# A change to a kernel

A Trainium2 kernel in raw Bass. Each change is traced through the code before it is run; then its result is given, and at the end why.

## The inputs

From the reference program:

~~~python
kernel_name = 'mk_adaln_d1_jaxref_r8_ed7e6e'
~~~

The reference program's inputs, by name, type and shape:

~~~text
L0_attn_x: float32 [16, 512, 128]
L0_attn_norm_g: float32 [128]
L0_attn_norm_b: float32 [128]
L0_attn_f_Win: float32 [512, 128]
L0_attn_f_convw: float32 [256, 1, 4]
L0_attn_f_convb: float32 [256]
L0_attn_f_Wx: float32 [40, 256]
L0_attn_f_Wdt: float32 [256, 8]
L0_attn_f_bdt: float32 [256]
L0_attn_f_Alog: float32 [256, 16]
L0_attn_f_D: float32 [256]
L0_attn_f_Wout: float32 [128, 256]
L0_attn_b_Win: float32 [512, 128]
L0_attn_b_convw: float32 [256, 1, 4]
L0_attn_b_convb: float32 [256]
L0_attn_b_Wx: float32 [40, 256]
L0_attn_b_Wdt: float32 [256, 8]
L0_attn_b_bdt: float32 [256]
L0_attn_b_Alog: float32 [256, 16]
L0_attn_b_D: float32 [256]
L0_attn_b_Wout: float32 [128, 256]
L0_ffn_gate_w: float32 [128, 8]
L0_ffn_ew1: float32 [8, 128, 256]
L0_ffn_ew2: float32 [8, 128, 256]
L0_ffn_ew3: float32 [8, 256, 128]
L0_ffn_sw1: float32 [128, 256]
L0_ffn_sw2: float32 [128, 256]
L0_ffn_sw3: float32 [256, 128]
L0_c: float32 [16, 128]
L0_wmod: float32 [128, 768]
~~~

## The kernel

This version passes the check below. Parts that the changes do not touch are left out, as marked.

~~~python
import concourse.bass as bass
from concourse import mybir
from contextlib import ExitStack
NB, T, D = 16, 512, 128
P = 128
NT = T // P
E = 2 * D
NH = E // P
N = 16
R = 8
TAPS = 4
NX = 8
NE = NX + 1
HID = 2 * D
EPS = 1e-5
STEPS = 2 * N
PAD = TAPS - 1
KINDS = 6
U, XD, DT, Z = 0, 2, 3, 5
PREP = 7
PIECES = 1 + 2 * PREP + NH
POSTB, PROJ, H2T, GATE, DOWN = 0, 2, 3, 4, 5
PREP_SLOT = (19, 0)
# ... lines 24 to 29 stand in the diff
DOWN_SLOTS = [slot for slot in range(10, 31) if slot not in (12, 13, 23)]
def piece(d, kind, half=0):
    return 1 + PREP * d + kind + half
def xn_piece(b):
    return 0 if isinstance(b, int) and b == 0 else PIECES * b - NH
def post_piece(b, half):
    no_xn = 1 if isinstance(b, int) and b == NB - 1 else 0
    return PIECES * b + PIECES - 1 + half - no_xn
def up_at(slot):
    return UP_SLOTS.index(slot) if slot in UP_SLOTS else None
def down_at(slot):
    return divmod(DOWN_SLOTS.index(slot), 2) if slot in DOWN_SLOTS else None
ORDER = [NX] + list(range(NX))
def adaln_mamba_moe(nc, t, out):
# ... lines 44 to 46 left out
    with ctx:
# ... lines 48 to 51 left out
        def sem(name):
            return ctx.enter_context(nc.semaphore(name))
        ident = sb("ident", [P, P])
        iota8 = sb("iota8", [P, NX])
        wdt_nat = [sb(f"wdt_nat{d}", [P, NH, R]) for d in range(2)]
        convw = [sb(f"convw{d}", [P, NH, TAPS]) for d in range(2)]
        convb = [sb(f"convb{d}", [P, NH]) for d in range(2)]
        bdt = [sb(f"bdt{d}", [P, NH]) for d in range(2)]
        skip = [sb(f"skip{d}", [P, NH]) for d in range(2)]
        alog = [sb(f"alog{d}", [P, NH, N]) for d in range(2)]
        aneg = [sb(f"aneg{d}", [P, NH, N]) for d in range(2)]
        wcT = [sb(f"wcT{d}", [D, NH, TAPS, P]) for d in range(2)]
        wzT = [sb(f"wzT{d}", [D, NH, P]) for d in range(2)]
        wxT = [sb(f"wxT{d}", [P, NH, R + 2 * N]) for d in range(2)]
        wdtT = [sb(f"wdtT{d}", [R, NH, P]) for d in range(2)]
        wout_both = sb("woutT", [P, 2, NH, D])
        woutT = [wout_both[:, d, :, :] for d in range(2)]
        norm = sb("norm", [P, 2])
# ... lines 70 to 72 left out
        w3 = sb("w3", [P, NE, 2, D])
# ... lines 74 to 76 left out
        cT = sb("cT", [D, NB])
        gsgn = sb("gsgn", [NB, 2, D])
        gabs = sb("gabs", [NB, 2, D])
        modA = sb("modA", [P, 3, D])
# ... lines 81 to 91 left out
        z1 = sb("z1", [P, NT, D])
        xn = sb("xn", [P, NT, D])
        xnT = sb("xnT", [D, T + 2 * PAD])
# ... lines 95 to 97 left out
        diag = sb("diag", [P, 2, NH, P])
        th = sb("th", [P, 4, T])
        u = [sb(f"u{d}", [P, NH, T]) for d in range(2)]
        zs = [sb(f"zs{d}", [P, NH, T]) for d in range(2)]
        xd = sb("xd", [R + 2 * N, T])
        xb = sb("xb", [P, NH, T])
        ab = sb("ab", [P, NH, T])
        dt_ = [sb(f"dt{d}", [P, NH, T]) for d in range(2)]
        v = [sb(f"v{d}", [P, NH, T]) for d in range(2)]
        bb = sb("bb", [P, 2, 2, T])
        bt = sb("bt", [P, 2, NH, T])
# ... lines 109 to 122 left out
        win_tap = [part(bt[:, :, :, :], P, d * NH * TAPS * D, [NH, TAPS, D]) for d in range(2)]
        win_nat = [part(g_[:, :, :, :], P, d * 4 * D, [4, D]) for d in range(2)]
        wx_nat = [part(g_[:, :, :, :], R + 2 * N, 8 * D + d * E, [E]) for d in range(2)]
        wout_nat = [part(g_[:, :, :, :], D, 12 * D + d * E, [E]) for d in range(2)]
        wmod = part(acc[0][:, :, :, :], D, 0, [KINDS * D])
        mod = part(acc[1][:, :, :, :], NB, 0, [KINDS, D])
# ... lines 129 to 153 left out
        psA = ps("psA", [P, NH * T])
        psY = ps("psY", [P, NT * E])
        psP = ps("psP", [P, T])
        F0 = ps("F0", [P, T])
        F1 = ps("F1", [P, T])
# ... lines 159 to 179 stand in the diff
        h1_s = sem("h1_s")
        hx_s = sem("hx_s")
        hxK_s = sem("hxK_s")
        wg_s = sem("wg_s")
        pP_full = sem("pP_full")
        pP_free = sem("pP_free")
        xh_s = sem("xh_s")
        th_s = sem("th_s")
        sp_s = sem("sp_s")
        dt_s = sem("dt_s")
        v_s = sem("v_s")
        brow_out = sem("brow_out")
        bb_in = [sem(f"bb_in{k}") for k in range(2)]
        cb_in = [sem(f"cb_in{k}") for k in range(2)]
        bt_s = sem("bt_s")
# ... lines 195 to 213 left out
        act_s = sem("act_s")
        facc_s = sem("facc_s")
        gw_s = sem("gw_s")
        wts_s = sem("wts_s")
        o_s = sem("o_s")
# ... lines 219 to 225 stand in the diff
        def wait(eng, s, value):
            if not (isinstance(value, int) and value <= 0):
                eng.wait_ge(s, value)
        def passes(eng, body):
            body(0, True, False, False)
            body(1, True, True, False)
            for b in range(2, NB - 1):
                body(b, True, True, False)
            body(NB - 1, True, True, True)
            body(NB, False, True, True)
# ... lines 236 to 242 stand in the diff
                for d in range(2):
# ... lines 244 to 260 stand in the diff
                    (w2[:, 0:NX, :], t["ew2"].rearrange("e d h -> d e h")),
                    (w3[:, 0:NX, :, :], t["ew3"].rearrange("e (k p) d -> p e k d", p=P)),
                    (w1[:, NX, :], t["sw1"]),
# ... lines 264 to 278 stand in the diff
                sp.wait_ge(pP_free, PIECES * b + piece(d, XD) + 1)
                sp.dma_start(bc_dram[d], xd[R:R + 2 * N, :]).then_inc(brow_out, 16)
            def rows_in(b, d, pair):
                used = 2 * (N * b + N * d // 2 + pair - 1)
                if pair == 0:
                    sp.wait_ge(brow_out, 16 * (2 * b + d + 1))
                wait(sp, bt_s, used)
                src = bc_dram[d, 2 * pair:2 * pair + 2, :].rearrange("n t -> (n t)").unsqueeze(0)
                sp.dma_start(bb[:, pair % 2, :, :].rearrange("p n t -> p (n t)"), src.broadcast_to([P, 2 * T]))\
                    .then_inc(bb_in[pair % 2], 16)
                wait(sp, g_s, 2 * used)
# ... lines 290 to 296 stand in the diff
            def body(b, scan, ffn, last):
                for slot in range(STEPS):
                    if scan and slot == PREP_SLOT[1] + XD_AT + 1:
                        rows_out(b, 1)
                    if scan and not last and slot == PREP_SLOT[0] + XD_AT + 1:
                        rows_out(b + 1, 0)
                    if slot % 2 == 0:
                        step = slot + 4
                        if scan and step < STEPS:
# ... lines 306 to 310 left out
                    if scan and slot == X2_SLOT:
                        wait(sp, wg_s, b)
                        row = mod_dram[bass.ds(b, 1), 2 * D:3 * D].broadcast_to([P, D])
                        sp.dma_start(modG[:, :], row).then_inc(modG_in, 16)
                    if slot == 0 and not (isinstance(b, int) and b < 2):
                        store(b - 2)
            def early(b, scan, ffn, last):
                if ffn:
                    fb = b - 1
                    wait(sp, o_s, 2 * fb)
                    row = mod_dram[bass.ds(fb, 1), 5 * D:6 * D].broadcast_to([P, D])
                    sp.dma_start(modF[:, :], row).then_inc(modF_in, 16)
# ... lines 323 to 335 left out
        def _(pool):
# ... lines 337 to 349 left out
            def bmul(step, d, n):
                wait(pool, h_s, NH * (step - 1))
                if n == 0:
                    pool.wait_ge(v_s, bmul.unit)
                if n % 2 == 0:
                    pool.wait_ge(bb_in[n // 2 % 2], 64 * bmul.unit + 16 * (n // 4) - 48)
                g.tensor_tensor(bt[:, n % 2, :, :], v[d][:, :, :],
                                bb[:, n // 2 % 2, n % 2, :].unsqueeze(1).broadcast_to([P, NH, T]),
                                ALU.mult).then_inc(bt_s, 1)
# ... lines 359 to 365 left out
            def norms(b, slot):
                if slot == RSTD_SLOT:
                    if isinstance(b, int) and b == 0:
                        pool.wait_ge(const_ok, CONSTS)
                    pool.wait_ge(lnA, 16 * b + 8)
                    wait(pool, zA, 8 * b)
                    moments(stat, rstd, rstdA, 8 * b)
                if slot == H1_SLOT:
                    pool.wait_ge(zA, 8 * b + 4)
                    pool.wait_ge(modA_in, 16 * b + 16)
                    wait(pool, pP_full, xn_piece(b - 1) + 1)
                    g.tensor_tensor(xn[:, :, :], z1[:, :, :], over_tiles(modA[:, 1, :]), ALU.mult).then_inc(h1_s, 1)
                    pool.wait_ge(h1_s, 2 * b + 1)
                    g.tensor_tensor(z1[:, :, :], xn[:, :, :], over_tiles(modA[:, 0, :]), ALU.add).then_inc(h1_s, 1)
                if slot == HX_SLOT:
                    wait(pool, hxK_s, b)
                    g.tensor_tensor(hx[:, :, :], z1[:, :, :], over_tiles(modA[:, 2, :]), ALU.mult).then_inc(hx_s, 1)
                if slot == HX_SLOT + 2:
                    pool.wait_ge(hx_s, 2 * b + 1)
                    g.tensor_tensor(hx[:, :, :], hx[:, :, :], x[:, :, :], ALU.add).then_inc(hx_s, 1)
                if slot == RSTD2_SLOT:
                    pool.wait_ge(lnA, 16 * b + 16)
                    moments(stat, rstd, rstdA, 8 * b + 4)
# ... lines 389 to 414 left out
            def ffn_side(fb, slot):
                if slot == GATE_SLOT + 2:
                    pool.wait_ge(ge_s, fb + 1)
                    g.tensor_tensor(gs[:, :], ge[:, :], ones[:, :], ALU.add).then_inc(gw_s, 1)
# ... lines 419 to 432 left out
            def gated_weights(b):
                pool.wait_ge(modG_in, 16 * b + 16)
                wait(pool, F2_full, (DOWN + NE) * (b - 1) + PROJ + 1)
                g.tensor_tensor(wg[:, :, :, :].rearrange("p a k d -> p (a k) d"),
                                wout_both[:, :, :, :].rearrange("p a k d -> p (a k) d"),
                                over_tiles(modG[:, :]), ALU.mult).then_inc(wg_s, 1)
            def side(b, slot, prep_b, prep_f, post_f):
                if post_f and slot == WG_SLOT:
                    gated_weights(b)
                if prep_f is not None:
                    norms(prep_f, slot)
                    if slot == PREP_SLOT[0] + DT_AT + 3:
                        make_dt(prep_f, 0)
                    if slot == PREP_SLOT[0] + V_AT:
                        make_v(prep_f, 0)
                if prep_b and slot == PREP_SLOT[1] + DT_AT + 3:
# ... lines 449 to 458 stand in the diff
                        nxt = slot + 1
                        if nxt < STEPS:
                            bmul.unit = 2 * b + 1 + nxt // N
                            bmul(STEPS * b + nxt, nxt // N, nxt % N)
                        elif not last:
                            bmul.unit = 2 * b + 3
                            bmul(STEPS * b + nxt, 0, 0)
                    if slot == 0 and not (isinstance(b, int) and b < 2):
                        output(b - 2)
                    if scan:
                        side(b, slot, True, None if last else b + 1, True)
                    if ffn:
                        ffn_side(b - 1, slot)
            passes(pool, body)
            output(NB - 1)
# ... lines 474 to 500 stand in the diff
                for half in range(NH):
                    wait(act_e, g_s, NH * (step - 1) + half + 1)
                    s.activation(psA[:, half * T:half * T + T], dt_[d][:, half, :], ACT.Exp,
                                 scale=aneg[d][:, half, n:n + 1]).then_inc(a_s, 1)
            def keep_y(b, d):
                act_e.wait_ge(y_s, STEPS * b + N * (d + 1))
                wait(act_e, F2_full, (DOWN + NE) * (b - 1) + PROJ + 1)
                for half in range(NH):
                    s.activation(yg[d][:, half, :], psY[:, half * T:half * T + T], ACT.Copy).then_inc(acc_s, 1)
            def take(b, pos):
                act_e.wait_ge(pP_full, PIECES * b + pos + 1)
            def silu(b, d, kind, half):
                at = (0 if kind == U else 2) + half
                take(b, piece(d, kind, half))
                if kind == U:
                    s.activation(psP[:, :], psP[:, :], ACT.Identity, scale=0.5,
                                 bias=convb[d][:, half:half + 1]).then_inc(xh_s, 1)
                    act_e.wait_ge(xh_s, 4 * b + 2 * d + half + 1)
                s.activation(th[:, at, :], psP[:, :], ACT.Tanh).then_inc(th_s, 1)
            def prep(b, d, k):
                if k - U_AT in (1, 4):
                    silu(b, d, U, (k - U_AT) // 3)
                if k == XD_AT:
                    take(b, piece(d, XD))
                    wait(act_e, brow_out, 16 * (2 * b + d))
                    s.activation(xd[:, :], psP[0:R + 2 * N, :], ACT.Copy).then_inc(pP_free, 1)
                if k - DT_AT in (0, 1):
# ... lines 528 to 530 left out
                    wait(act_e, dt_s, 2 * b + d)
                    s.activation(ab[:, half, :], psP[:, :], ACT.Abs, bias=bdt[d][:, half:half + 1]).then_inc(sp_s, 1)
                    s.activation(xb[:, half, :], psP[:, :], ACT.Relu,
                                 bias=bdt[d][:, half:half + 1]).then_inc(pP_free, 1)
# ... lines 535 to 538 left out
            def ln1p(b, d):
                act_e.wait_ge(sp_s, 5 * (2 * b + d) + 4)
                s.activation(ab[:, :, :], ab[:, :, :], ACT.Ln, bias=1.0).then_inc(sp_s, 1)
                s.preload_act_table(ACT.Exp)
            def normalize(dst, x_, stat_, rstd_, sig):
                for i in range(NT):
                    s.activation(dst[:, i, :], x_[:, i, :], ACT.Identity, scale=rstd_[:, i:i + 1],
                                 bias=stat_[:, i, 4:5]).then_inc(sig, 1)
            def norms(b, slot):
                if slot == Z1_SLOT:
                    act_e.wait_ge(rstdA, 8 * b + 4)
                    wait(act_e, hx_s, 2 * b)
                    normalize(z1, x, stat, rstd, zA)
                if slot == XNORM_SLOT:
                    act_e.wait_ge(rstdA, 8 * b + 8)
                    normalize(xn, z1, stat, rstd, zA)
            def side(b, slot, prep_b, prep_f):
                if prep_f is not None:
                    norms(prep_f, slot)
                    if slot == XN_SLOT:
                        act_e.wait_ge(pP_full, xn_piece(prep_f) + 1)
                        s.activation(xnT[:, PAD:PAD + T], psP[:, :], ACT.Identity, scale=norm[:, 0:1],
                                     bias=norm[:, 1:2]).then_inc(pP_free, 1)
                    prep(prep_f, 0, slot - PREP_SLOT[0])
                if prep_b:
                    prep(b, 1, slot - PREP_SLOT[1])
            def expert_turns(fb, k):
                if k is not None:
                    at = 2 * NE * fb + k
                    act_e.wait_ge(F0_full, at + 1)
                    wait(act_e, pf_s, at - 1)
                    s.activation(tf[:, k % 2, :], F0[:, :], ACT.Tanh, scale=0.5).then_inc(tf_s, 1)
                    act_e.wait_ge(F1_full, at + 1)
                    wait(act_e, act_s, at - 2)
                    s.activation(gf[:, k % 3, :], F1[:, :], ACT.Copy).then_inc(F1_free, 1)
            def ffn_side(fb, slot):
                if slot == LN3_SLOT + 1:
                    act_e.wait_ge(rstdF_s, 4 * fb + 4)
                    wait(act_e, F2_full, (DOWN + NE) * fb)
                    normalize(zF, x2, statF, rstdF, zF_s)
                if slot == H2T_SLOT:
                    act_e.wait_ge(F2_full, (DOWN + NE) * fb + H2T + 1)
                    act_e.wait_ge(modF_in, 32 * fb + 32)
                    s.activation(h2T[:, :], F2[:, :], ACT.Identity, scale=modC[:, 1:2], bias=modC[:, 0:1])\
                        .then_inc(F2_free, 1)
                if slot == GATE_SLOT + 1:
                    act_e.wait_ge(gate_s, GATES * fb + GATE_D)
                    s.activation(ge[:, :], gd[:, :], ACT.Exp).then_inc(ge_s, 1)
                if down_at(slot) == (0, 1):
# ... lines 588 to 599 stand in the diff
                    if slot == 0 and ffn:
                        keep_y(b - 1, 1)
                    if slot == N and scan:
                        keep_y(b, 0)
                    if ffn:
                        expert_turns(b - 1, up_at(slot - 1))
                    if scan and nxt < STEPS:
                        exps(STEPS * b + nxt, b, nxt // N, nxt % N)
                    elif scan and not last:
# ... lines 609 to 611 left out
                    if scan and slot == PREP_SLOT[1] + LN1P_AT:
                        ln1p(b, 1)
                    if scan:
                        if slot == X2_SLOT + 2:
                            wait(act_e, F2_free, (DOWN + 1) * (b - 1) + PROJ + 1)
                            act_e.wait_ge(hx_s, 2 * b + 2)
                            s.activation(hxK[:, :, :], hx[:, :, :], ACT.Copy).then_inc(hxK_s, 1)
                    if ffn:
# ... lines 620 to 625 stand in the diff
            w = nc.vector
            w.memset(xnT[:, 0:PAD], 0.0).then_inc(const_ok, 1)
# ... lines 628 to 660 stand in the diff
                for half in range(NH):
                    dve.wait_ge(a_s, NH * step + half + 1)
                    ah = psA[:, half * T:half * T + T][:, order]
                    w.tensor_tensor_scan(ah, ah, bt[:, n % 2, half, :][:, order], 0.0, ALU.mult, ALU.add)\
                        .then_inc(h_s, 1)
            def read_out(step, b, d, n, half):
# ... lines 667 to 671 left out
                w.tensor_tensor(g_[:, n % 2, half, :], psA[:, half * T:half * T + T], cb[:, n // 2 % 2, n % 2, :],
                                ALU.mult).then_inc(g_s, 1)
# ... lines 674 to 680 left out
            def norms(b, slot):
                if slot == STAT_SLOT:
                    dve.wait_ge(x_in, 16 * b + 16)
                    wait(dve, rstdA, 8 * b)
                    statistics(x, st, stat, lnA, 16 * b)
                if slot == STAT2_SLOT:
                    dve.wait_ge(h1_s, 2 * b + 2)
                    statistics(z1, st, stat, lnA, 16 * b + 8)
            def silu(b, d, kind, half):
                at = (0 if kind == U else 2) + half
                dve.wait_ge(th_s, 8 * b + 4 * d + at + 1)
# ... lines 692 to 695 left out
                dst = (u if kind == U else zs)[d][:, half, :]
# ... lines 697 to 748 left out
            def expert_sum(fb, slot):
                down = down_at(slot)
                if down and down[0] and down[1]:
# ... lines 752 to 757 left out
                    for i in range(NT):
                        w.scalar_tensor_tensor(facc[:, i, :], F2[:, i * D:i * D + D],
                                               wts[:, i, ORDER[e]:ORDER[e] + 1], facc[:, i, :],
                                               ALU.mult, ALU.add).then_inc(facc_s, 1)
# ... lines 762 to 776 left out
                if slot == GATE_SLOT + 3:
                    gate_weights(fb)
            def side(b, slot, prep_b, prep_f, post_f):
                if prep_f is not None:
                    norms(prep_f, slot)
# ... lines 782 to 789 stand in the diff
                    step = STEPS * b + slot
# ... lines 791 to 796 stand in the diff
                        read_out(step, b, slot // N, slot % N, 1)
                    if scan_:
                        side(b, slot, True, None if last else b + 1, True)
                    if ffn:
                        ffn_side(b - 1, slot)
# ... lines 802 to 804 left out
            passes(dve, body)
        @block.tensor
        def _(pe):
            m = nc.tensor
            pe.wait_ge(ident_ok, 2)
# ... lines 810 to 838 stand in the diff
                for half in range(NH):
                    pe.wait_ge(g_s, NH * step + half + 1)
                    for i in range(NT):
                        last = m.matmul(psY[:, half * T + i * P:half * T + i * P + P],
                                        g_[:, n % 2, half, i * P:i * P + P], ident[:, :], is_transpose=True,
                                        start=(n == 0 and i == 0), stop=(n == N - 1),
                                        skip_group_check=True)
                last.then_inc(y_s, 1)
            def prep(b, d, k):
                def open_piece(kind, half=0):
                    wait(pe, pP_free, PIECES * b + piece(d, kind, half))
                if k - U_AT in (0, 1, 3, 4):
# ... lines 851 to 853 left out
                    for j in (2, 3) if late else (0, 1):
                        lo = j if d == 0 else 2 * PAD - j
                        last = m.matmul(psP[:, :], wcT[d][:, half, j, :], xnT[:, lo:lo + T],
                                        start=(j == 0), stop=(j == TAPS - 1))
                    if late:
                        last.then_inc(pP_full, 1)
                    return
                if k == XD_AT:
                    open_piece(XD)
                    for half in range(NH):
                        last = m.matmul(psP[0:R + 2 * N, :], wxT[d][:, half, :], u[d][:, half, :],
                                        start=(half == 0), stop=(half == NH - 1))
                    last.then_inc(pP_full, 1)
                if k - DT_AT in (0, 1):
                    open_piece(DT, k - DT_AT)
                    m.matmul(psP[:, :], wdtT[d][:, k - DT_AT, :], xd[0:R, :], start=True, stop=True).then_inc(pP_full, 1)
# ... lines 870 to 873 left out
            def skip_and_turn(bank, d, half):
                m.matmul(bank[:, :], diag[:, d, half, :], u[d][:, half, :], start=True, stop=False)
                for i in range(NT):
                    last = m.matmul(bank[:, i * P:i * P + P], acc[d][:, half, i, :], ident[:, :],
                                    start=False, stop=(i == NT - 1))
                return last
            def side(b, slot, prep_b, prep_f, post_f):
                if post_f and slot in (POST_F_SLOT, POST_F_SLOT + 1):
                    half = slot - POST_F_SLOT
                    pe.wait_ge(acc_s, 4 * b + 2)
                    wait(pe, pP_free, post_piece(b, half))
                    skip_and_turn(psP, 0, half).then_inc(pP_full, 1)
                if prep_f is not None:
                    if slot == XN_SLOT:
                        pe.wait_ge(zA, 8 * prep_f + 8)
                        wait(pe, pP_free, xn_piece(prep_f))
                        for i in range(NT):
                            last = m.transpose(psP[:, i * P:i * P + P], xn[:, i, :], ident[:, :])
                        last.then_inc(pP_full, 1)
                    prep(prep_f, 0, slot - PREP_SLOT[0])
                if prep_b:
                    prep(b, 1, slot - PREP_SLOT[1])
            def ffn_side(fb, slot):
                free = (DOWN + 1) * fb
                if slot - POSTB_SLOT in (0, 1):
                    half = slot - POSTB_SLOT
                    if half == 0:
                        pe.wait_ge(acc_s, 4 * fb + 4)
                        wait(pe, facc_s, NX * NT * fb)
                    else:
                        pe.wait_ge(F2_free, free + POSTB + half)
                    skip_and_turn(F2, 1, half).then_inc(F2_full, 1)
# ... lines 906 to 911 stand in the diff
                        last = m.transpose(F2[:, i * P:i * P + P], zF[:, i, :], ident[:, :])
                    last.then_inc(F2_full, 1)
                k = up_at(slot)
                if k is not None:
                    x_, half = ORDER[k // 2], k % 2
# ... lines 917 to 925 left out
            def ffn_late(fb, slot):
                free = (DOWN + 1) * fb
                if slot - PROJ_SLOT in (0, 1):
                    if slot == PROJ_SLOT:
                        pe.wait_ge(pP_free, post_piece(fb, NH))
                        pe.wait_ge(F2_free, free + PROJ)
                        pe.wait_ge(wg_s, fb + 1)
                    for i in (0, 1) if slot == PROJ_SLOT else (2, 3):
                        for k in range(2 * NH):
                            last = m.matmul(F2[:, i * D:i * D + D], yg[k // NH][:, k % NH, i * P:i * P + P],
                                            wg[:, k // NH, k % NH, :], start=(k == 0), stop=(k == 2 * NH - 1))
                    if slot == PROJ_SLOT + 1:
                        last.then_inc(F2_full, 1)
                if slot == GATE_SLOT:
                    pe.wait_ge(F2_free, free + GATE)
                    for i in range(NT):
                        last = m.matmul(F2[:, i * NX:(i + 1) * NX], h2T[:, i * P:i * P + P], gate_w[:, :],
                                        start=True, stop=True)
                    last.then_inc(F2_full, 1)
                down = down_at(slot)
                if down:
# ... lines 947 to 952 left out
                            pe.wait_ge(facc_s, NX * NT * fb + NT * (e - 1))
                    for i in (2 * part, 2 * part + 1):
                        for half in range(2):
                            last = m.matmul(F2[:, i * D:i * D + D], act[:, e % 3, half, i * P:i * P + P],
# ... lines 957 to 964 stand in the diff
                    if slot > 0 and scan_:
                        sum_y(step - 1, 4 * b + 2 * ((slot - 1) // N), (slot - 1) % N)
                    elif slot == 0 and ffn:
                        sum_y(step - 1, 4 * b - 2, N - 1)
# ... lines 969 to 1000 left out
~~~

## The check

Each version is built for the chip and then run in the instruction-level simulator with its race detector on. The run must end, and the outputs must be finite and agree with the reference within bounds. A version can fail by a data race, a semaphore race, a deadlock, NaN or inf, wrong values, a read of memory that it has not written, or a refusal by the build. The simulator fills memory that was never written with NaN and refuses most reads of bytes that still belong to an earlier tile.

## Change 1, to the kernel above

~~~diff
--- before.py
+++ after.py
@@ -24,6 +24,7 @@
 U_AT, XD_AT, DT_AT, LN1P_AT, Z_AT, V_AT = 0, 6, 7, 9, 10, 11
 STAT_SLOT, RSTD_SLOT, Z1_SLOT, H1_SLOT, STAT2_SLOT, RSTD2_SLOT, XNORM_SLOT, XN_SLOT = 8, 9, 10, 12, 13, 14, 15, 16
 HX_SLOT, WG_SLOT = 21, 25
+HALVE_SLOT = 13
 POST_F_SLOT = 17
 POSTB_SLOT, PROJ_SLOT, X2_SLOT, LN3_SLOT, H2T_SLOT, GATE_SLOT = 1, 3, 4, 4, 6, 7
 UP_SLOTS = [slot for slot in range(7, 28) if slot not in (9, 10, 22)]
@@ -159,21 +160,27 @@
         F2 = ps("F2", [P, T])
         bc_dram = nc.dram_tensor("bc_rows", (2, 2 * N, T), f32, kind="Internal").ap()
         mod_dram = nc.dram_tensor("mod_table", (NB, KINDS * D), f32, kind="Internal").ap()
-        loaded = sem("loaded")
+        w_in = [sem(f"w_in{d}") for d in range(2)]
+        small_in = sem("small_in")
+        ffn_in = sem("ffn_in")
         diag_ok = sem("diag_ok")
         c_loaded = sem("c_loaded")
+        wmod_in = sem("wmod_in")
         const_ok = sem("const_ok")
         ident_ok = sem("ident_ok")
         taps_ok = sem("taps_ok")
         wt_tr = sem("wt_tr")
         wt_ev = sem("wt_ev")
+        a_exp = sem("a_exp")
         halved = sem("halved")
+        w3_half = sem("w3_half")
         c_step = sem("c_step")
         mod_mm = sem("mod_mm")
         mod_v = sem("mod_v")
         mod_out = sem("mod_out")
         x_in = sem("x_in")
         modA_in = sem("modA_in")
+        ga_in = sem("ga_in")
         lnA = sem("lnA")
         rstdA = sem("rstdA")
         zA = sem("zA")
@@ -219,7 +226,7 @@
         out_d = sem("out_d")
         GATES = 14
         GATE_D = 12
-        LOADS = 16 * 27
+        LARGE, SMALL, FFN_LOADS = 16 * 5, 16 * 10, 16 * 7
         MOD_STEPS = 12
         CONSTS = 7
         block = ctx.enter_context(nc.Block())
@@ -236,7 +243,7 @@
         @block.sync
         def _(sp):
             sp.dma_start(c_nat[:, :], t["c"]).then_inc(c_loaded, 16)
-            sp.dma_start(wmod[:, :], t["wmod"]).then_inc(c_loaded, 16)
+            sp.dma_start(wmod[:, :], t["wmod"]).then_inc(wmod_in, 16)
             sp.dma_start(x[:, :, :], t["x"][0:1].rearrange("a (k p) d -> p (a k) d", p=P)).then_inc(x_in, 16)
             small = nc.allow_non_contiguous_dma(reason="small weight columns")
             with small:
@@ -244,17 +251,34 @@
                     w = t["fb"[d]]
                     for dst, src in (
                         (win_nat[d][:, :, :], w["Win"].rearrange("(k p) d -> p k d", p=P)),
+                        (convw[d][:, :, :], w["convw"].rearrange("(k p) a j -> p k (a j)", p=P)),
                         (wx_nat[d][:, :], w["Wx"]),
                         (wdt_nat[d][:, :, :], w["Wdt"].rearrange("(k p) r -> p k r", p=P)),
                         (wout_nat[d][:, :], w["Wout"]),
-                        (convw[d][:, :, :], w["convw"].rearrange("(k p) a j -> p k (a j)", p=P)),
+                    ):
+                        sp.dma_start(dst, src).then_inc(w_in[d], 16)
+                sp.wait_ge(mod_v, 2)
+                sp.dma_start(mod_dram[:, 0:2 * D], mod[:, 0:2, :].rearrange("b k d -> b (k d)")).then_inc(mod_out, 16)
+                for d in range(2):
+                    w = t["fb"[d]]
+                    for dst, src in (
                         (convb[d][:, :], w["convb"].rearrange("(k p) -> p k", p=P)),
                         (bdt[d][:, :], w["bdt"].rearrange("(k p) -> p k", p=P)),
-                        (skip[d][:, :], w["D"].rearrange("(k p) -> p k", p=P)),
+                    ):
+                        sp.dma_start(dst, src).then_inc(small_in, 16)
+                sp.wait_ge(mod_out, 16)
+                sp.dma_start(modA[:, 0:2, :].rearrange("p k d -> p (k d)"),
+                             mod_dram[0:1, 0:2 * D].broadcast_to([P, 2 * D])).then_inc(modA_in, 16)
+                for d in range(2):
+                    w = t["fb"[d]]
+                    for dst, src in (
                         (alog[d][:, :, :], w["Alog"].rearrange("(k p) n -> p k n", p=P)),
                         (norm[:, d:d + 1], t["norm_g" if d == 0 else "norm_b"].rearrange("(p a) -> p a", a=1)),
+                        (skip[d][:, :], w["D"].rearrange("(k p) -> p k", p=P)),
                     ):
-                        sp.dma_start(dst, src).then_inc(loaded, 16)
+                        sp.dma_start(dst, src).then_inc(small_in, 16)
+                sp.wait_ge(mod_v, MOD_STEPS)
+                sp.dma_start(mod_dram[:, 2 * D:], mod[:, 2:, :].rearrange("b k d -> b (k d)")).then_inc(mod_out, 16)
                 for dst, src in (
                     (gate_w[:, :], t["gate_w"]),
                     (w1[:, 0:NX, :], t["ew1"].rearrange("e d h -> d e h")),
@@ -264,15 +288,13 @@
                     (w2[:, NX, :], t["sw2"]),
                     (w3[:, NX, :, :], t["sw3"].rearrange("(k p) d -> p k d", p=P)),
                 ):
-                    sp.dma_start(dst, src).then_inc(loaded, 16)
-            sp.wait_ge(mod_v, MOD_STEPS)
-            sp.dma_start(mod_dram, mod[:, :, :].rearrange("b k d -> b (k d)")).then_inc(mod_out, 16)
-            sp.wait_ge(mod_out, 16)
+                    sp.dma_start(dst, src).then_inc(ffn_in, 16)
+            sp.wait_ge(mod_out, 32)
+            sp.dma_start(modA[:, 2, :], mod_dram[0:1, 2 * D:3 * D].broadcast_to([P, D])).then_inc(ga_in, 16)
             def load(b):
-                wait(sp, hx_s, 2 * b)
-                if not (isinstance(b, int) and b == 0):
-                    sp.dma_start(x[:, :, :], t["x"][bass.ds(b, 1)].rearrange("a (k p) d -> p (a k) d", p=P))\
-                        .then_inc(x_in, 16)
+                sp.wait_ge(hx_s, 2 * b)
+                sp.dma_start(x[:, :, :], t["x"][bass.ds(b, 1)].rearrange("a (k p) d -> p (a k) d", p=P))\
+                    .then_inc(x_in, 16)
                 row = mod_dram[bass.ds(b, 1), 0:3 * D].broadcast_to([P, 3 * D])
                 sp.dma_start(modA[:, :, :].rearrange("p k d -> p (k d)"), row).then_inc(modA_in, 16)
             def rows_out(b, d):
@@ -290,7 +312,6 @@
                 src = bc_dram[d, N + 2 * pair:N + 2 * pair + 2, :].rearrange("n t -> (n t)").unsqueeze(0)
                 sp.dma_start(cb[:, pair % 2, :, :].rearrange("p n t -> p (n t)"), src.broadcast_to([P, 2 * T]))\
                     .then_inc(cb_in[pair % 2], 16)
-            load(0)
             rows_out(0, 0)
             rows_in(0, 0, 0)
             rows_in(0, 0, 1)
@@ -449,10 +470,14 @@
                     make_dt(b, 1)
                 if prep_b and slot == PREP_SLOT[1] + V_AT:
                     make_v(b, 1)
-            for slot in range(STEPS):
-                side(-1, slot, False, 0, False)
-            bmul.unit = 1
-            bmul(0, 0, 0)
+            norms(0, RSTD_SLOT)
+            norms(0, RSTD2_SLOT)
+            pool.wait_ge(h1_s, 2)
+            pool.wait_ge(ga_in, 16)
+            norms(0, HX_SLOT)
+            norms(0, HX_SLOT + 2)
+            pool.wait_ge(v_s, 1)
+            pool.wait_ge(bb_in[0], 16)
             def body(b, scan, ffn, last):
                 for slot in range(STEPS):
                     if scan:
@@ -474,27 +499,23 @@
         @block.scalar
         def _(act_e):
             s = nc.scalar
-            act_e.wait_ge(c_loaded, 32)
+            act_e.wait_ge(c_loaded, 16)
             s.activation(c_th[:, :], c_nat[:, :], ACT.Tanh, scale=0.5).then_inc(c_step, 1)
             act_e.wait_ge(c_step, 3)
             s.activation(cT[:, :], F0[:, 0:NB], ACT.Copy).then_inc(c_step, 1)
-            act_e.wait_ge(loaded, LOADS)
-            for d in range(2):
-                s.activation(aneg[d][:, :, :], alog[d][:, :, :], ACT.Exp).then_inc(halved, 1)
-            act_e.wait_ge(halved, 2)
-            for d in range(2):
-                s.activation(aneg[d][:, :, :], aneg[d][:, :, :], ACT.Copy, scale=-1.0).then_inc(halved, 1)
-                s.activation(convb[d][:, :], convb[d][:, :], ACT.Copy, scale=0.5).then_inc(halved, 1)
-            s.activation(w3[:, :, :, :], w3[:, :, :, :], ACT.Copy, scale=0.5).then_inc(halved, 1)
-            for d in range(2):
+            def weights_out(d, taps, rest):
                 act_e.wait_ge(wt_tr, d + 1)
-                s.activation(wcT[d][:, :, :, :], psA[:, 0:NH * TAPS * P], ACT.Copy).then_inc(wt_ev, 1)
-                s.activation(wzT[d][:, :, :], psY[:, 0:NH * P], ACT.Copy, scale=0.5).then_inc(wt_ev, 1)
-                s.activation(wxT[d][:, :, :], psY[:, 2 * P:4 * P].rearrange("p (k c) -> p k c", c=P)[:, :, 0:R + 2 * N],
+                for bank, half, n in taps:
+                    s.activation(wcT[d][:, half:half + n, :, :], bank, ACT.Copy).then_inc(wt_ev, 1)
+                z, dt_out = rest
+                s.activation(wzT[d][:, :, :], z[:, 0:NH * P], ACT.Copy, scale=0.5).then_inc(wt_ev, 1)
+                s.activation(wxT[d][:, :, :], z[:, 2 * P:4 * P].rearrange("p (k c) -> p k c", c=P)[:, :, 0:R + 2 * N],
                              ACT.Copy).then_inc(wt_ev, 1)
-                s.activation(wdtT[d][:, :, :], psY[0:R, 4 * P:6 * P], ACT.Copy).then_inc(wt_ev, 1)
-                s.activation(woutT[d][:, :, :], psY[:, 6 * P:8 * P], ACT.Copy).then_inc(wt_ev, 1)
-            act_e.wait_ge(halved, 7)
+                s.activation(wdtT[d][:, :, :], dt_out[0:R, 0:NH * P], ACT.Copy).then_inc(wt_ev, 1)
+                s.activation(woutT[d][:, :, :], dt_out[:, 2 * P:4 * P], ACT.Copy).then_inc(wt_ev, 1)
+            def halve_w3():
+                act_e.wait_ge(ffn_in, FFN_LOADS)
+                s.activation(w3[:, :, :, :], w3[:, :, :, :], ACT.Copy, scale=0.5).then_inc(w3_half, 1)
             def exps(step, b, d, n):
                 if n == 0:
                     act_e.wait_ge(dt_s, 2 * b + d + 1)
@@ -588,12 +609,49 @@
                     act_e.wait_ge(F2_full, (DOWN + NE) * fb + DOWN + 1)
                     wait(act_e, o_s, 2 * fb)
                     s.activation(facc[:, :, :], F2[:, :], ACT.Copy).then_inc(F2_free, 1)
-            for slot in range(STEPS):
-                side(-1, slot, False, 0)
-                if slot == PREP_SLOT[0] + LN1P_AT:
-                    ln1p(0, 0)
+            def first_u(bank, half):
+                act_e.wait_ge(pP_full, piece(0, U, half) + 1)
+                s.activation(bank, bank, ACT.Identity, scale=0.5, bias=convb[0][:, half:half + 1]).then_inc(xh_s, 1)
+                act_e.wait_ge(xh_s, half + 1)
+                s.activation(th[:, half, :], bank, ACT.Tanh).then_inc(th_s, 1)
+            def first_dt(bank, half):
+                act_e.wait_ge(pP_full, piece(0, DT, half) + 1)
+                s.activation(ab[:, half, :], bank, ACT.Abs, bias=bdt[0][:, half:half + 1]).then_inc(sp_s, 1)
+            def first_exp(half):
+                act_e.wait_ge(sp_s, 2 * half + 1)
+                s.activation(ab[:, half, :], ab[:, half, :], ACT.Exp, scale=-1.0).then_inc(sp_s, 1)
+            def first_z(bank, half):
+                act_e.wait_ge(pP_full, piece(0, Z, half) + 1)
+                s.activation(th[:, 2 + half, :], bank, ACT.Tanh).then_inc(th_s, 1)
+            norms(0, Z1_SLOT)
+            weights_out(0, [(psA[:, :], 0, NH)], (psY[:, 0:T], psY[:, T:2 * T]))
+            weights_out(1, [(F0[:, :], 0, 1), (F1[:, :], 1, 1)], (psP, F2))
+            act_e.wait_ge(small_in, SMALL)
+            for d in range(2):
+                s.activation(convb[d][:, :], convb[d][:, :], ACT.Copy, scale=0.5).then_inc(halved, 1)
+            norms(0, XNORM_SLOT)
+            act_e.wait_ge(pP_full, xn_piece(0) + 1)
+            s.activation(xnT[:, PAD:PAD + T], psP[:, :], ACT.Identity, scale=norm[:, 0:1], bias=norm[:, 1:2])\
+                .then_inc(pP_free, 1)
+            for d in range(2):
+                s.activation(aneg[d][:, :, :], alog[d][:, :, :], ACT.Exp).then_inc(a_exp, 1)
+            act_e.wait_ge(a_exp, 2)
+            for d in range(2):
+                s.activation(aneg[d][:, :, :], aneg[d][:, :, :], ACT.Copy, scale=-1.0).then_inc(halved, 1)
+            act_e.wait_ge(halved, 4)
+            first_u(F0[:, :], 0)
+            first_u(F1[:, :], 1)
+            act_e.wait_ge(pP_full, piece(0, XD) + 1)
+            s.activation(xd[:, :], psA[0:R + 2 * N, 0:T], ACT.Copy).then_inc(pP_free, 1)
+            first_dt(psA[:, T:2 * T], 0)
+            first_exp(0)
+            first_dt(psY[:, 0:T], 1)
+            first_exp(1)
+            ln1p(0, 0)
+            exps(0, 0, 0, 0)
+            first_z(F2[:, :], 0)
+            first_z(psP[:, :], 1)
             act_e.wait_ge(const_ok, CONSTS)
-            exps(0, 0, 0, 0)
             def body(b, scan, ffn, last):
                 for slot in range(STEPS):
                     nxt = slot + 1
@@ -620,6 +678,8 @@
                         ffn_side(b - 1, slot)
                     if scan:
                         side(b, slot, True, None if last else b + 1)
+                    if b == 0 and slot == HALVE_SLOT:
+                        halve_w3()
             passes(act_e, body)
         @block.vector
         def _(dve):
@@ -628,33 +688,35 @@
             w.memset(xnT[:, PAD + T:], 0.0).then_inc(const_ok, 1)
             dve.wait_ge(c_step, 1)
             w.scalar_tensor_tensor(c_silu[:, :], c_th[:, :], 1.0, c_nat[:, :], ALU.add, ALU.mult).then_inc(c_step, 1)
-            dve.wait_ge(mod_mm, 1)
-            for k in range(KINDS):
-                src = (F0, F1)[k // 4][0:NB, (k % 4) * D:(k % 4) * D + D]
-                w.tensor_scalar(mod[:, k, :], src, 0.5, 1.0 if k % 3 == 1 else 0.0, ALU.mult, ALU.add)\
-                    .then_inc(mod_v, 1)
-            dve.wait_ge(mod_v, KINDS)
-            gates = mod[:, 2:6:3, :]
-            w.tensor_scalar(gsgn[:, :, :], gates, 0.0, 2.0, ALU.is_ge, ALU.mult).then_inc(mod_v, 1)
-            w.scalar_tensor_tensor(gabs[:, :, :], gates, -1.0, gates, ALU.mult, ALU.max).then_inc(mod_v, 1)
-            dve.wait_ge(mod_v, KINDS + 2)
-            w.tensor_scalar(gabs[:, :, :], gabs[:, :, :], 0.25, None, ALU.max).then_inc(mod_v, 1)
-            w.tensor_scalar(gsgn[:, :, :], gsgn[:, :, :], -1.0, None, ALU.add).then_inc(mod_v, 1)
-            dve.wait_ge(mod_v, KINDS + 4)
-            for k in range(2):
-                w.tensor_tensor(mod[:, 2 + 3 * k, :], gsgn[:, k, :], gabs[:, k, :], ALU.mult).then_inc(mod_v, 1)
-            dve.wait_ge(loaded, LOADS)
-            for d in range(2):
+            def mod_rows(kinds):
+                for k in kinds:
+                    src = (F0, F1)[k // 4][0:NB, (k % 4) * D:(k % 4) * D + D]
+                    w.tensor_scalar(mod[:, k, :], src, 0.5, 1.0 if k % 3 == 1 else 0.0, ALU.mult, ALU.add)\
+                        .then_inc(mod_v, 1)
+            def gate_rows():
+                dve.wait_ge(mod_v, KINDS)
+                gates = mod[:, 2:6:3, :]
+                w.tensor_scalar(gsgn[:, :, :], gates, 0.0, 2.0, ALU.is_ge, ALU.mult).then_inc(mod_v, 1)
+                w.scalar_tensor_tensor(gabs[:, :, :], gates, -1.0, gates, ALU.mult, ALU.max).then_inc(mod_v, 1)
+                dve.wait_ge(mod_v, KINDS + 2)
+                w.tensor_scalar(gabs[:, :, :], gabs[:, :, :], 0.25, None, ALU.max).then_inc(mod_v, 1)
+                w.tensor_scalar(gsgn[:, :, :], gsgn[:, :, :], -1.0, None, ALU.add).then_inc(mod_v, 1)
+                dve.wait_ge(mod_v, KINDS + 4)
+                for k in range(2):
+                    w.tensor_tensor(mod[:, 2 + 3 * k, :], gsgn[:, k, :], gabs[:, k, :], ALU.mult).then_inc(mod_v, 1)
+            def taps(d):
+                dve.wait_ge(w_in[d], LARGE)
                 for half in range(NH):
                     for j in range(TAPS):
                         w.tensor_scalar(win_tap[d][:, half, j, :], win_nat[d][:, half, :],
                                         convw[d][:, half, j:j + 1], None, ALU.mult).then_inc(taps_ok, 1)
-            dve.wait_ge(ident_ok, 2)
-            for d in range(2):
-                for half in range(NH):
-                    w.tensor_scalar(diag[:, d, half, :], ident[:, :], skip[d][:, half:half + 1], None, ALU.mult)\
-                        .then_inc(diag_ok, 1)
-            dve.wait_ge(mod_v, MOD_STEPS)
+            def diagonals():
+                dve.wait_ge(ident_ok, 2)
+                dve.wait_ge(small_in, SMALL)
+                for d in range(2):
+                    for half in range(NH):
+                        w.tensor_scalar(diag[:, d, half, :], ident[:, :], skip[d][:, half:half + 1], None, ALU.mult)\
+                            .then_inc(diag_ok, 1)
             def scan(step, d, n):
                 order = slice(None) if d == 0 else slice(None, None, -1)
                 dve.wait_ge(bt_s, step + 1)
@@ -782,8 +844,48 @@
                     prep(prep_f, 0, slot - PREP_SLOT[0])
                 if prep_b:
                     prep(b, 1, slot - PREP_SLOT[1])
-            for slot in range(STEPS):
-                side(-1, slot, False, 0, False)
+            def first_u(bank, half):
+                dve.wait_ge(th_s, half + 1)
+                w.scalar_tensor_tensor(u[0][:, half, :], th[:, half, :], 1.0, bank, ALU.add, ALU.mult)\
+                    .then_inc(pP_free, 1)
+            def first_dt(bank, half):
+                dve.wait_ge(sp_s, 2 * half + 1)
+                w.tensor_scalar(xb[:, half, :], bank, bdt[0][:, half:half + 1], 0.0, ALU.add, ALU.max)\
+                    .then_inc(pP_free, 1)
+            def first_z(bank, half):
+                dve.wait_ge(th_s, 2 + half + 1)
+                w.scalar_tensor_tensor(zs[0][:, half, :], th[:, 2 + half, :], 1.0, bank, ALU.add, ALU.mult)\
+                    .then_inc(pP_free, 1)
+            norms(0, STAT_SLOT)
+            dve.wait_ge(mod_mm, 1)
+            mod_rows((0, 1))
+            taps(0)
+            dve.wait_ge(mod_mm, 2)
+            mod_rows((2, 3, 4, 5))
+            taps(1)
+            dve.wait_ge(zA, 4)
+            dve.wait_ge(modA_in, 16)
+            w.tensor_tensor(xn[:, :, :], z1[:, :, :], modA[:, 1, :].unsqueeze(1).broadcast_to([P, NT, D]), ALU.mult)\
+                .then_inc(h1_s, 1)
+            dve.wait_ge(h1_s, 1)
+            w.tensor_tensor(z1[:, :, :], xn[:, :, :], modA[:, 0, :].unsqueeze(1).broadcast_to([P, NT, D]), ALU.add)\
+                .then_inc(h1_s, 1)
+            norms(0, STAT2_SLOT)
+            gate_rows()
+            diagonals()
+            first_u(F0[:, :], 0)
+            first_u(F1[:, :], 1)
+            first_dt(psA[:, T:2 * T], 0)
+            first_dt(psY[:, 0:T], 1)
+            dve.wait_ge(sp_s, 5)
+            dve.wait_ge(pP_free, piece(0, DT, 1) + 1)
+            w.tensor_tensor(dt_[0][:, :, :], xb[:, :, :], ab[:, :, :], ALU.add).then_inc(dt_s, 1)
+            dve.wait_ge(dt_s, 1)
+            w.tensor_tensor(v[0][:, :, :], u[0][:, :, :], dt_[0][:, :, :], ALU.mult).then_inc(v_s, 1)
+            dve.wait_ge(v_s, 1)
+            dve.wait_ge(bb_in[0], 16)
+            w.tensor_tensor(bt[:, 0, :, :], v[0][:, :, :], bb[:, 0, 0, :].unsqueeze(1).broadcast_to([P, NH, T]),
+                            ALU.mult).then_inc(bt_s, 1)
             dve.wait_ge(const_ok, CONSTS)
             def body(b, scan_, ffn, last):
                 for slot in range(STEPS):
@@ -791,6 +893,9 @@
                     if scan_:
                         scan(step, slot // N, slot % N)
                         read_out(step, b, slot // N, slot % N, 0)
+                    if b == 0 and slot == 0:
+                        first_z(F2[:, :], 0)
+                        first_z(psP[:, :], 1)
                     if ffn:
                         expert_silu(b - 1, slot)
                     if scan_:
@@ -810,29 +915,26 @@
             pe.wait_ge(c_step, 2)
             m.transpose(F0[:, 0:NB], c_silu[:, :], ident[0:NB, 0:NB]).then_inc(c_step, 1)
             pe.wait_ge(c_step, 4)
-            m.matmul(F0[0:NB, :], cT[:, :], wmod[:, 0:T], start=True, stop=True)
+            pe.wait_ge(wmod_in, 16)
+            m.matmul(F0[0:NB, :], cT[:, :], wmod[:, 0:T], start=True, stop=True).then_inc(mod_mm, 1)
             m.matmul(F1[0:NB, 0:2 * D], cT[:, :], wmod[:, T:KINDS * D], start=True, stop=True).then_inc(mod_mm, 1)
-            pe.wait_ge(loaded, LOADS)
-            for d in range(2):
+            def weights_in(d, tap_banks, z, dt_out):
                 pe.wait_ge(taps_ok, NH * TAPS * (d + 1))
-                if d:
-                    pe.wait_ge(wt_ev, 5)
+                pe.wait_ge(w_in[d], LARGE)
                 for half in range(NH):
                     for j in range(TAPS):
-                        col = (half * TAPS + j) * P
-                        m.transpose(psA[:, col:col + P], win_tap[d][:, half, j, :], ident[:, :])
-                    m.transpose(psY[:, half * P:half * P + P], win_nat[d][:, NH + half, :], ident[:, :])
+                        m.transpose(tap_banks[half][:, j * P:j * P + P], win_tap[d][:, half, j, :], ident[:, :])
+                    m.transpose(z[:, half * P:half * P + P], win_nat[d][:, NH + half, :], ident[:, :])
                     k = R + 2 * N
-                    m.transpose(psY[:, (2 + half) * P:(2 + half) * P + k], wx_nat[d][:, half * P:half * P + P],
+                    m.transpose(z[:, (2 + half) * P:(2 + half) * P + k], wx_nat[d][:, half * P:half * P + P],
                                 ident[0:k, 0:k])
-                    m.transpose(psY[0:R, (4 + half) * P:(5 + half) * P], wdt_nat[d][:, half, :], ident[:, :])
-                    last = m.transpose(psY[:, (6 + half) * P:(7 + half) * P], wout_nat[d][:, half * P:half * P + P],
+                    m.transpose(dt_out[0:R, half * P:(1 + half) * P], wdt_nat[d][:, half, :], ident[:, :])
+                    last = m.transpose(dt_out[:, (2 + half) * P:(3 + half) * P], wout_nat[d][:, half * P:half * P + P],
                                        ident[:, :])
                 last.then_inc(wt_tr, 1)
+            weights_in(0, (psA[:, 0:T], psA[:, T:2 * T]), psY[:, 0:T], psY[:, T:2 * T])
             pe.wait_ge(mod_v, KINDS)
-            pe.wait_ge(diag_ok, 2 * NH)
-            pe.wait_ge(wt_ev, 10)
-            pe.wait_ge(halved, 7)
+            weights_in(1, (F0[:, :], F1[:, :]), psP, F2)
             def sum_y(step, kept, n):
                 if n == 0:
                     wait(pe, acc_s, kept)
@@ -906,6 +1008,9 @@
             def expert_up(fb, slot):
                 free = (DOWN + 1) * fb
                 if slot == H2T_SLOT:
+                    if fb == 0:
+                        pe.wait_ge(ffn_in, FFN_LOADS)
+                        pe.wait_ge(w3_half, 1)
                     pe.wait_ge(zF_s, NT * fb + NT)
                     pe.wait_ge(F2_free, free + H2T)
                     for i in range(NT):
@@ -957,8 +1062,30 @@
                                             w3[:, ORDER[e], half, :], start=(half == 0), stop=(half == 1))
                     if part == 1:
                         last.then_inc(F2_full, 1)
-            for slot in range(STEPS):
-                side(-1, slot, False, 0, False)
+            def first_u(bank, half):
+                for j in range(TAPS):
+                    last = m.matmul(bank, wcT[0][:, half, j, :], xnT[:, j:j + T], start=(j == 0), stop=(j == TAPS - 1))
+                last.then_inc(pP_full, 1)
+            pe.wait_ge(zA, 8)
+            pe.wait_ge(wt_ev, 11)
+            for i in range(NT):
+                last = m.transpose(psP[:, i * P:i * P + P], xn[:, i, :], ident[:, :])
+            last.then_inc(pP_full, 1)
+            pe.wait_ge(pP_free, 1)
+            pe.wait_ge(const_ok, 2)
+            first_u(F0[:, :], 0)
+            first_u(F1[:, :], 1)
+            pe.wait_ge(pP_free, piece(0, XD))
+            for half in range(NH):
+                last = m.matmul(psA[0:R + 2 * N, 0:T], wxT[0][:, half, :], u[0][:, half, :],
+                                start=(half == 0), stop=(half == NH - 1))
+            last.then_inc(pP_full, 1)
+            pe.wait_ge(pP_free, piece(0, DT))
+            m.matmul(psA[:, T:2 * T], wdtT[0][:, 0, :], xd[0:R, :], start=True, stop=True).then_inc(pP_full, 1)
+            m.matmul(psY[:, 0:T], wdtT[0][:, 1, :], xd[0:R, :], start=True, stop=True).then_inc(pP_full, 1)
+            m.matmul(F2[:, :], wzT[0][:, 0, :], xnT[:, PAD:PAD + T], start=True, stop=True).then_inc(pP_full, 1)
+            m.matmul(psP[:, :], wzT[0][:, 1, :], xnT[:, PAD:PAD + T], start=True, stop=True).then_inc(pP_full, 1)
+            pe.wait_ge(diag_ok, 2 * NH)
             def body(b, scan_, ffn, last):
                 for slot in range(STEPS):
                     step = STEPS * b + slot
~~~

### Trace

1. Hunks in order.
 - Constants: HALVE_SLOT = 13.
 - Semaphores: `loaded` splits into `w_in[0..1]`, `small_in`, `ffn_in`. New: `wmod_in`, `a_exp`, `w3_half`, `ga_in`. LARGE 80, SMALL 160, FFN_LOADS 112.
 - SP: reordered loads, mod_dram stored in two parts, modA loaded in two parts, `load(0)` gone.
 - Pool: the prologue loop and `bmul(0, 0, 0)` are removed. Four norm calls and waits on h1_s, ga_in, v_s, bb_in[0] replace them.
 - ACT: `weights_out`, `halve_w3` and a straight-line first prep over F0, F1, psA, psY, F2, psP.
 - DVE: split mod rows, taps and diagonals; first h1, u, xb, dt, v, bt and zs.
 - PE: split weight transposes and a straight-line first prep.

2. Load counts. Per d, w_in gets Win, convw, Wx, Wdt, Wout: 5 × 16 = 80. small_in gets 2 × 2 + 2 × 3 = 10 loads, 160. ffn_in gets seven, 112. All three waits ask for the full total, so no partial DMA count can pass.

3. Mod table. SP waits mod_v 2 and stores kinds 0 and 1; mod_out reaches 16. modA[0:2] is loaded, with modA_in 16. SP then waits mod_v 12, which needs DVE's `gate_rows`. That follows h1 on DVE, which needs only modA_in 16 and zA 4, both obtainable earlier. All small loads are issued before the mod_v 12 wait, so `diagonals` creates no cycle. modA[2] follows mod_out 32 and raises ga_in, on which Pool waits before HX. `load(1)` waits hx_s 2. This closes.

4. PSUM in weight setup. Could PE overwrite F0 or F1 while DVE reads mod rows? `weights_in(1, ...)` follows `pe.wait_ge(mod_v, KINDS)`, six reads done. F0 is read for kinds 0 and 1 while PE writes F1, a different bank. Evacuations: d=0 gives 1 + 4 = 5, d=1 gives 2 + 4 = 6; PE waits wt_ev 11. Correct.

5. Can `pe.wait_ge(const_ok, 2)` be met by increments other than the xnT memsets? PE has already waited zA 8. That needs rstdA 8, and Pool's `norms(0, RSTD_SLOT)` waits const_ok 7 before producing rstdA. All seven have arrived before PE reaches its wait. Closed.

6. Piece counts. xn 0, U 1 and 2, XD 3, DT 4 and 5, Z 6 and 7. PE raises pP_full to 1, 2, 3, 4, 5, 6, 7, 8. pP_free: ACT xnT 1, DVE u 2 and 3, ACT xd 4, DVE xb 5 and 6, DVE zs 7 and 8. PE waits 1, 3 and 4 match. th_s goes u0, u1, z0, z1 = 1..4; xh_s ends at 2, and d=1 expects 3. sp_s: Abs 1, Exp 2, Abs 3, Exp 4, Ln 5.

7. First dt on DVE. `first_dt` writes xb[:, 0] after sp_s 1 and xb[:, 1] after sp_s 3, each `.then_inc(pP_free, 1)`, reaching 5 and 6. The next DVE instruction adds `xb` and `ab` after `dve.wait_ge(sp_s, 5)` and `dve.wait_ge(pP_free, piece(0, DT, 1) + 1)`, i.e. pP_free 6. Does either wait order the xb write before the read?
 - sp_s 5 is ACT's Ln over `ab`. ACT's chain Abs, Exp, Ln does not wait on DVE's xb writes.
 - pP_free 6 is the second xb write's own increment.
 So nothing but the wait on pP_free 6 orders them. VectorE's skill page states that the DRAIN does not make a same-engine read-after-write safe, with stale tails measured when no semaphore separates two consecutive ops. Here the second xb write and the add are consecutive. This write and read of xb[:, 1] rest on that wait.

8. Do neighbouring dependent DVE pairs carry waits? h1 waits h1_s 1, v waits dt_s 1, bt waits v_s 1, and gate rows wait mod_v 6, 8 and 10. The u read by v is ordered by pP_free 3, then PE, then ACT's sp_s. The xb read waits pP_free 6.

9. bt_s. DVE's first bt write raises bt_s to 1. Pool, after v_s 1 and bb_in[0] 16, enters body slot 0 and calls `bmul(1, 0, 1)`. Its h_s wait is for 0 and is skipped, and n = 1 needs no other wait. That also raises bt_s. Can scan(0)'s `dve.wait_ge(bt_s, 1)` be met by Pool's increment? Both increments follow v_s 1 and nothing orders them, so yes. It is an exposure, later than step 7's access.

10. Remaining places. `exps(0, 0, 0, 0)` waits dt_s 1 before writing psA. F2 and psP for Z follow wt_ev 11 and pP_free 1. mod and wmod in acc: mod is stored before ga_in, on which Pool's later bmul depends, and keep_y comes after that. w3_half is raised once in batch 0 at slot 13 and is awaited at batch 1's H2T slot. Each closes.

11. Weighing. The xb read leans on step 7's one wait and comes before scan(0). The bt_s ambiguity follows it and concerns a semaphore. The forecast is that the race detector reports the xb access on the Vector engine first; the bt_s overlap is the alternative.

Verdict before the run: it fails with a data race (chance of passing: 6 in 100).

### Result

The version failed with a semaphore race.

~~~text
SemaphoreRace: DVE (I-10318) waits for semaphore $141 bt_s >= 1, which can be met by Pool (I-1396) (incremented it to 1) and also by DVE (I-10315) (incremented it to 2): on hardware the wait may pass after either.
~~~

## Trying a fix

Step 9: DVE I-10318 is scan(0)'s wait; Pool I-1396 is `bmul(1, 0, 1)`, DVE I-10315 the first `bt` write. Pool must wait for `bt_s` 1 before its body. Step 7's `xb` read, unreported here, gets a second wait on `pP_free` 6 as well.

~~~diff
--- before.py
+++ after.py
@@ -479,4 +479,5 @@
             pool.wait_ge(v_s, 1)
             pool.wait_ge(bb_in[0], 16)
+            pool.wait_ge(bt_s, 1)
             def body(b, scan, ffn, last):
                 for slot in range(STEPS):
@@ -880,4 +881,5 @@
             dve.wait_ge(sp_s, 5)
             dve.wait_ge(pP_free, piece(0, DT, 1) + 1)
+            dve.wait_ge(pP_free, piece(0, DT, 1) + 1)
             w.tensor_tensor(dt_[0][:, :, :], xb[:, :, :], ab[:, :, :], ALU.add).then_inc(dt_s, 1)
             dve.wait_ge(dt_s, 1)
~~~

Only the Vector engine's increment can then meet count 1, and every Pool increment of `bt_s` follows it. `pP_free` 6 counts both `xb` writes; 7 and 8 come later on the same engine. Neither wait closes a cycle: the first `bt` write needs nothing that Pool does after its new wait. The remaining risk is a fault behind this one, in the left-out readers of `zs` or in the `const_ok` 2 wait. Chance of passing: 77 in 100.

The patched version passed the check.

The run confirms that the two waits pass the check; it does not test them apart, so it does not show that the `pP_free` wait was needed, and the patched version was not run on a chip. The patch cures the `bt_s` fault and keeps the change's first prep. It gives up letting Pool's `bmul(1, 0, 1)` run beside DVE's product 0. The new `pP_free` wait beside the older one is redundant.

## Why change 1 failed

The message applies this rule, for increments of 1: an increment that a wait is not meant to count, and that the waiting engine does not already know to have arrived, must be ordered after the wait, or after the increments that the wait counts. Pool's increment was ordered after neither `scan(0)`'s wait nor DVE's increment. Before the change, Pool made products 0 and 1, so its program order protected the count.

Chip harm is unclear. An early pass removes the completion wait between DVE's write and its scan. The stale part that the Trainium skill's vector page measured for a tile is the writer's tail, here half 1; half 0 is scanned first.

The trace in hindsight. Step 9 found the reported race, with the right two increments. Step 11 then ranked it below step 7's `xb` access and forecast a report there first, which was false: the failing run got past that access to scan(0) without one. The verdict's data race was false with it. The wait before the add is on `pP_free` 6, which counts both `xb` writes, so step 7's pair was ordered and no report was due there. The Trainium skill's stale-read rule concerns consecutive ops with no semaphore between them, and step 11 ranked first a pair that has one.

The `bt_s` fault had no such wait. `pool.wait_ge(v_s, 1)` next to DVE's added `.then_inc(bt_s, 1)` breaks that rule directly and deserved first rank.

The patched version orders step 7's pair by `pP_free` 6, as the failing version already did. Without that wait, ACT's `Ln` probably delays the add on a chip but does not order it by semaphore.

To carry over. When a prologue moves the first increment of a shared counting semaphore to another engine, check that the next increment is ordered after that first one, or after the wait that counts it, directly or through other waits. A wait on their common input alone gives neither order. Rank such a race above a same-engine pair whose second instruction already waits on the first one's increment.
